# Sigmoid attention followed by a top-4 mixture of experts

A Trainium2 kernel in raw Bass, and a series of changes to it. Each change is traced through the code, then its result is given.

The kernel runs attention and routing over batches, then an expert network over blocks of 128 listed token rows. Pool gathers a block's rows from `t_rows` and scatter-adds finished rows to `out`; the tensor engine transposes and multiplies; the scalar engine makes the `hi` halves and sigmoids; the vector engine makes the `lo` halves, adds biases and writes `y_sb`. Each of these four engines has the first blocks written out straight and then enters `over_experts`, whose loops count blocks in registers. Semaphores such as `xt_mm`, `b_mm`, `xt_ready`, `y_ready`, `yo_ready` and `added` count one step per block (16 for `added`), and waits on those counts order every reuse of `xg`, `xt_hi`, `y_sb` and `y_out`.

## The inputs

The reference program's inputs, by name, type and shape:

~~~text
x: float32 [8, 256, 512]
ctx_2048: float32 [8, 256, 512]
g_xattn: float32 [1]
g_ffn: float32 [1]
L0_ffn_norm_w: float32 [512]
L0_ffn_gate_w: float32 [16, 512]
L0_ffn_gate_b: float32 [16]
L0_ffn_w1: float32 [16, 1024, 512]
L0_ffn_b1: float32 [16, 1024]
L0_ffn_w2: float32 [16, 512, 512]
L0_ffn_b2: float32 [16, 512]
~~~

## The kernel

This version passes the check below. Parts that the changes do not touch are left out, as marked.

~~~python
import math
from contextlib import ExitStack
import concourse.bass as bass
from concourse import mybir
ALU = mybir.AluOpType
ACT = mybir.ActivationFunctionType
AX = mybir.AxisListType
F32 = mybir.dt.float32
F32R = mybir.dt.float32r
I32 = mybir.dt.int32
U32 = mybir.dt.uint32
P = 128
TOPK = 4
EARLY = 3
LIMIT = 7.0
ALPHA = 1.702
SIGMOID_LIMIT = 1.0 / (1.0 + math.exp(-ALPHA * LIMIT))
EPS = 1e-5
DMA = 16
PIECE = 1024
def gated_attention_moe(nc, x, ctx_k, ctx_v, gates_in, norm_w, gate_wt, gate_b, w_cat, b_cat, out):
    T, H = x.shape
    B = ctx_v.shape[0]
    S = T // B
    E = gate_b.shape[0]
    I = H
    J = S // P
    KT = H // P
    WCOLS = w_cat.shape[2]
    W1COLS = KT * 2 * I
    NP1 = W1COLS // PIECE
    NPW = WCOLS // PIECE
    SHARE = NPW // 3
    PER_LOAD = 1
    LOADS = NPW // PER_LOAD
    BPE = T // P
    CAP = E * BPE
    MAXB = T * TOPK // P + E + 6
    MAXG = MAXB + 5
    PAIRS = J * TOPK
    t_rows = nc.dram_tensor("t_rows", [T + 2 * P, H], F32, kind="Internal").ap()
    list_rows = nc.dram_tensor("list_rows", [P * CAP, 2], F32, kind="Internal").ap()
    with ExitStack() as ctx:
        def sb(name, shape, dt=F32, stack=ctx):
            return stack.enter_context(nc.sbuf_tensor(name, shape, dt))
        def sem(name):
            return ctx.enter_context(nc.semaphore(name))
# ... lines 48 to 152 left out
        ps = [ctx.enter_context(nc.psum_tensor(f"bank{i}", [P, 512], F32)) for i in range(8)]
# ... lines 154 to 196 left out
        ht_mm, ht_hi_ready, ht_ready = sem("ht_mm"), sem("ht_hi_ready"), sem("ht_ready")
        y_mm, y_ready, yo_ready = sem("y_mm"), sem("y_ready"), sem("yo_ready")
        gate_set, index_set, added = sem("gate_set"), sem("index_set"), sem("added")
        last_set, yl_ready = sem("last_set"), sem("yl_ready")
        x_v = x.rearrange("(b j p) h -> b p j h", j=J, p=P)
# ... lines 202 to 204 left out
        t_v = t_rows[0:T, :].rearrange("(b j p) h -> b p j h", j=J, p=P)
        def wait_past(eng, s, value):
            if not isinstance(value, int) or value > 0:
                eng.wait_ge(s, value)
        def entries_of(b):
            own = max(b - (B - 3), 0) if isinstance(b, int) else 0
            return places[own], entries[own]
        def rows_of(g):
            if not isinstance(g, int):
                return xg
            return xg_second if g in (1, 4) else xg_third if g == 2 else xg
        def at(view, b):
            return view[bass.ds(b, 1)].squeeze(0) if not isinstance(b, int) else view[b]
        def last_of(eng, e):
            return eng.snap(eng.value_load(last_block[0:1, e], min_val=0, max_val=MAXB - EARLY) + EARLY)
        def over_experts(eng, block, alone=None):
            def more(e, parity, share, start, end):
                with eng.If(start < end):
                    if alone is None or share == 3:
                        with eng.Fori(start, end) as before:
                            block(e, parity, before + 1, before, False, 3)
                    else:
                        block(e, parity, start + 1, start, False, share)
                        more(e, parity, share + 1, start + 1, end)
                if alone is not None and share < 3:
                    with eng.If(end <= start):
                        for k in range(share, 3):
                            alone(e, parity, k, start)
            def expert(e, parity):
                before = last_of(eng, bass.ds(e - 1, 1))
                end = last_of(eng, bass.ds(e, 1))
                block(e, parity, before + 1, before, True, 0)
                more(e, parity, 1, before + 1, end)
            eng.wait_ge(table_ready, 1)
            more(0, 0, 3, EARLY, last_of(eng, slice(0, 1)))
            with eng.Fori(1, E - 1, 2) as e:
                expert(e, 1)
                expert(e + 1, 0)
            expert(E - 1, (E - 1) % 2)
            return last_of(eng, slice(E - 1, E))
        block_ = ctx.enter_context(nc.Block())
        @block_.sync
        def _(sp):
            def load_raw(e, parts):
                for k in parts:
                    c = slice(k * PER_LOAD * PIECE, (k + 1) * PER_LOAD * PIECE)
                    sp.dma_start(raw[:, c], w_cat[bass.ds(e, 1), :, c].squeeze(0)).then_inc(raw_in[k], DMA)
            def load_bias(e, parity):
                sp.dma_start(bias[:, parity, :], b_cat[bass.ds(e, 1), :].squeeze(0).partition_broadcast(P)
                             ).then_inc(bias_in, DMA)
            for j in range(J):
                sp.dma_start(x_sb[:, 0, j], x_v[0, :, j]).then_inc(x_in if j == J - 1 else x_tile_in, DMA)
            sp.dma_start(k_sb[:], at(k_v, 0)).then_inc(k_in, DMA)
            for dst, src in ((gate_in_sb[:], gates_in.partition_broadcast(P)),
# ... lines 259 to 263 left out
            def load_x(b):
                sp.wait_ge(x_in, DMA * b)
                sp.dma_start(x_sb[:, bass.ds(b % 4, 1)].squeeze(1), at(x_v, b)).then_inc(x_in, DMA)
            def load_k(b):
                sp.wait_ge(s_mm[KT - 1], b)
                sp.dma_start(k_sb[:], at(k_v, b)).then_inc(k_in, DMA)
            def load_v(b):
                sp.wait_ge(o_mm[J - 1], b)
                sp.dma_start(v_sb[:], at(v_v, b)).then_inc(v_in, DMA)
            def stores(b):
                sp.wait_ge(t_ready, J * (b + 1))
                sp.dma_start(at(t_v, b), t_sb[:]).then_inc(t_out, DMA)
                sp.wait_ge(base_ready, b + 1)
                sp.dma_start(at(out_v, b), base[:]).then_inc(base_out, DMA)
            for i in (1, 2, 3):
                sp.wait_ge(x_in, DMA * i)
# ... lines 280 to 289 left out
            def load_second(parts):
                for k in parts:
                    sp.wait_ge(hi_ready, (k + 1) * PER_LOAD)
                    sp.wait_ge(lo_ready, (k + 1) * PER_LOAD)
                    load_raw(1, [k])
# ... lines 295 to 319 left out
            sp.wait_ge(list_late, DMA * PAIRS * 2)
            sp.dma_start(lists[:, 0:CAP, :], list_rows.rearrange("(p c) w -> p c w", p=P)).then_inc(list_in, DMA)
            sp.wait_ge(table_ready, 1)
            def expert_loads(e, parity, last_prev):
                sp.wait_ge(y_ready, last_prev + 1)
                load_bias(e + 1, 1 - parity)
            def raw_loads(e):
                for k in range(LOADS):
                    sp.wait_ge(hi_ready, NPW * (e + 1) + (k + 1) * PER_LOAD)
                    sp.wait_ge(lo_ready, NPW * (e + 1) + (k + 1) * PER_LOAD)
                    load_raw(e + 2, [k])
            raw_loads(0)
# ... lines 332 to 343 left out
        def _(pool):
# ... lines 345 to 354 left out
            def scatter_entries(b, out=list_out):
                pool.wait_ge(entry_ready, b + 1)
                pool.sem_inc(pool_gate, 1)
                place, entry = entries_of(b)
                for j in range(J):
                    for k in range(TOPK):
                        pool.indirect_dma_start(
                            out=list_rows, out_offset=bass.IndirectOffsetOnAxis(
                                ap=place[:, j, k:k + 1].bitcast(U32), axis=0),
                            in_=entry[:, j, k, :], in_offset=None).then_inc(out, DMA)
            pool.wait_ge(pads_out, DMA)
            scatter_entries(0)
            with pool.Fori(1, B - 3) as b:
                scatter_entries(b)
            def column(n):
                return pool.value_load(block_col[0:1, bass.ds(n, 1)], min_val=0, max_val=CAP + 2)
            def gather_early(k, column_of, into, landed):
                pool.tensor_copy(first_idx[:, k:k + 1], column_of).then_inc(pool_own, 1)
                pool.wait_ge(pool_own, k + 1)
                pool.sem_inc(pool_gate, 1)
                pool.indirect_dma_start(
                    out=into[:].bitcast(F32), out_offset=None, in_=t_rows,
                    in_offset=bass.IndirectOffsetOnAxis(ap=first_idx[:, k:k + 1], axis=0)).then_inc(landed, DMA)
            def gather(g):
                c = column(g + 1)
                pool.wait_ge(gathered, DMA * (g - 3))
                pool.sem_inc(pool_gate, 1)
                pool.tensor_copy(gather_idx[:], lists[:, bass.ds(c, 1), 0]).then_inc(pool_own, 1)
                pool.wait_ge(xt_mm, 4 if isinstance(g, int) and g == 5 else g)
                pool.wait_ge(pool_own, g + 1)
                pool.sem_inc(pool_gate, 1)
                pool.indirect_dma_start(
                    out=xg[:].bitcast(F32), out_offset=None, in_=t_rows,
                    in_offset=bass.IndirectOffsetOnAxis(ap=gather_idx[:], axis=0)).then_inc(gathered, DMA)
            def send(n, listed):
                wait_past(pool, added, DMA * (n - 1))
                pool.sem_inc(pool_gate, 1)
                pool.tensor_copy(add_idx[:], listed[:, 0:1]).then_inc(index_set, 1)
                if not isinstance(n, int):
                    pool.wait_ge(gate_set, n)
                    pool.wait_ge(y_ready, n)
                    pool.sem_inc(pool_gate, 1)
                    pool.tensor_scalar(y_out[:], y_sb[:], add_gate[:, 0:1], None, ALU.mult).then_inc(yo_ready, 1)
                pool.wait_ge(index_set, n)
                pool.wait_ge(yo_ready, n)
                pool.sem_inc(pool_gate, 1)
                pool.indirect_dma_start(
                    out=out, out_offset=bass.IndirectOffsetOnAxis(ap=add_idx[:], axis=0),
                    in_=y_out[:], in_offset=None, compute_op=ALU.add).then_inc(added, DMA)
            def add_rows(n):
                listed = lists[:, bass.ds(column(n), 1), :].squeeze(1)
                pool.wait_ge(yo_ready, n - 1)
                pool.sem_inc(pool_gate, 1)
                pool.tensor_copy(add_gate[:], listed[:, 1:2]).then_inc(gate_set, 1)
                send(n, listed)
            pool.wait_ge(first_in, DMA)
            pool.wait_ge(t_out, DMA * (B - 3))
            pool.wait_ge(spare_out, 2 * DMA)
            gather_early(0, first_list[:, 0:1, 0], xg, gathered)
            gather_early(1, first_list[:, 1:2, 0], xg_third, third_in)
            scatter_entries(B - 3)
            pool.wait_ge(first_more, DMA)
            pool.wait_ge(t_out, DMA * (B - 2))
            gather_early(2, first_list[:, 2:3, 0], xg_second, second_in)
            scatter_entries(B - 2, list_late)
            scatter_entries(B - 1, list_late)
            pool.wait_ge(base_out, DMA * B)
            pool.wait_ge(list_in, DMA)
            pool.wait_ge(t_out, DMA * B)
            pool.wait_ge(xt_mm, 2)
            gather_early(3, lists[:, 2:3, 0], xg, gathered)
            send(1, first_list[:, 0, :])
            gather_early(4, lists[:, 3:4, 0], xg_second, second_in)
            pool.wait_ge(table_ready, 1)
            def block(e, parity, g, before, first, share):
                if isinstance(e, int) and e == 0:
                    gather(g + 2)
                    add_rows(before)
                else:
                    add_rows(before)
                    gather(g + 2)
            pool.sem_inc(gate_set, 2)
            gather(5)
            send(2, lists[:, 1, :])
            last = over_experts(pool, block)
            final = lists[:, bass.ds(column(last + 1), 1), :].squeeze(1)
            pool.tensor_copy(last_gate[:], final[:, 1:2]).then_inc(last_set, 1)
            pool.tensor_copy(last_idx[:], final[:, 0:1]).then_inc(last_set, 1)
            add_rows(last)
            pool.wait_ge(last_set, 2)
            pool.wait_ge(yl_ready, 1)
            pool.indirect_dma_start(
                out=out, out_offset=bass.IndirectOffsetOnAxis(ap=last_idx[:], axis=0),
                in_=y_last[:], in_offset=None, compute_op=ALU.add).then_inc(added, DMA)
            pool.wait_ge(added, DMA * (last + 1))
            pool.wait_ge(gathered, DMA * last)
            pool.wait_ge(second_in, 2 * DMA)
            pool.wait_ge(third_in, DMA)
        @block_.scalar
        def _(act):
            def split_hi(e, parity, k):
                c = slice(k * PIECE, (k + 1) * PIECE)
                act.wait_ge(raw_in[k // PER_LOAD], DMA * (e + 1))
                act.activation(w_hi[parity][:, c], raw[:, c], ACT.Copy).then_inc(hi_ready, 1)
            def roots(r):
                act.wait_ge(radicand_ready, r + 1)
                act.activation(root[:], radicand[:], ACT.Sqrt).then_inc(root_ready, 1)
            def x_of(b, j):
                if isinstance(b, int):
                    return x_sb[:, b % 4, j, :]
                return x_sb[:, bass.ds(b % 4, 1), j, :].squeeze(1)
            def q_rows(b):
                act.wait_ge(norm_ready, b + 1)
                wait_past(act, s_mm[KT - 1], b)
                for j in range(J - 1 if isinstance(b, int) and b == 0 else J):
                    ins = act.activation(q[:, j, :], x_of(b, j), ACT.Identity, scale=inverse[:, 0, j:j + 1],
                                         bias=shift[:, 0, j:j + 1])
                ins.then_inc(q_ready, 1)
            def z_rows(b):
                act.wait_ge(norm_ready, b + 3)
                wait_past(act, t_ready, J * b)
                for j in range(J):
                    act.activation(z[:, j, :], x1[:, j, :], ACT.Identity, scale=inverse[:, 1, j:j + 1],
                                   bias=shift[:, 1, j:j + 1]).then_inc(z_ready, 1)
            def base_rows(b):
                wait_past(act, base_out, DMA * b)
                for j in range(J):
                    ins = act.activation(base[:, j, :], x1[:, j, :], ACT.Identity, scale=base_scale[:, j:j + 1],
                                         bias=base_shift[:, j:j + 1])
                ins.then_inc(base_ready, 1)
            def sigmoids(b, ns):
                for n in ns:
                    act.wait_ge(s_mm[n], b + 1)
                    if n == 0:
                        wait_past(act, o_mm[J - 1], b)
                    act.activation(score[:, n, :], ps_s[n % 3][:], ACT.Sigmoid, scale=float(S) ** -0.5
                                   ).then_inc(s_sig[n], 1)
            def turned_out(b):
                wait_past(act, logit_mm, b)
                for j in range(J):
                    act.wait_ge(tt_mm, J * b + j + 1)
                    act.activation(t_t[:, j].rearrange("p k t -> p (k t)"), ps_t[j][:], ACT.Copy
                                   ).then_inc(tt_ready, 1)
            def gate_sigmoid(b):
                act.wait_ge(diff_ready, b + 1)
                act.activation(sig[:], diff[:], ACT.Sigmoid).then_inc(sig_ready, 1)
# ... lines 501 to 507 left out
            act.wait_ge(ident_ready, 1)
            act.activation(ident_r[:], ident[:], ACT.Copy).then_inc(ident_r_ready, 1)
            act.wait_ge(pool_const, 3)
            act.activation(upper_r[:], upper[:], ACT.Copy)
            act.wait_ge(dve_const, 1)
            act.activation(ones_r[:], ones[:], ACT.Copy).then_inc(count_const, 1)
            def round_(b, q_row=True, pieces=()):
                sigmoids(b, [0])
                roots(b + 1)
                z_rows(b - 1)
                sigmoids(b, range(1, KT))
                turned_out(b - 1)
                if q_row:
                    q_rows(b + 1)
                for k in pieces:
                    split_hi(0, 0, k)
                base_rows(b - 1)
                gate_sigmoid(b - 1)
# ... lines 526 to 529 left out
            round_(B - 2, pieces=range(2, 4))
            round_(B - 1, False, pieces=range(4, NPW))
            def rows_turned(g):
                act.wait_ge(xt_mm, g + 1)
                wait_past(act, b_mm, g)
                act.activation(xt_hi[:].rearrange("p k t -> p (k t)"), ps_x[:], ACT.Copy).then_inc(xt_hi_ready, 1)
            act.sem_inc(ht_ready, 1)
            def hidden_turned(g):
                act.wait_ge(ht_mm, g + 1)
                act.activation(ht_hi[:].rearrange("p k t -> p (k t)"), ps_h[:], ACT.Copy).then_inc(ht_hi_ready, 1)
            def split_some(e, parity, share, start, end):
                if share < 3 and not (isinstance(e, int) and e == E - 1):
                    for k in range(share * SHARE + start, share * SHARE + end):
                        split_hi(e + 1, 1 - parity, k)
            def gate_of_rows(g):
                act.wait_ge(a_ready, g + 1)
                act.activation(up_s[:], up_a[:], ACT.Sigmoid, scale=ALPHA).then_inc(sg_ready, 1)
            def scale_rows(n, listed):
                wait_past(act, added, DMA * (n - 1))
                act.wait_ge(y_ready, n)
                act.activation(y_out[:], y_sb[:], ACT.Copy, scale=listed[:, 1:2]).then_inc(yo_ready, 1)
            def block(e, parity, g, before, first, share):
                hidden_turned(before)
                split_some(e, parity, share, 0, SHARE // 2)
                gate_of_rows(g)
                rows_turned(g + 1)
                split_some(e, parity, share, SHARE // 2, SHARE)
            rows_turned(0)
            roots(B + 1)
            z_rows(B - 1)
            turned_out(B - 1)
            gate_of_rows(0)
            rows_turned(1)
            gate_sigmoid(B - 1)
            base_rows(B - 1)
            act.wait_ge(x1_ready, B)
            for k in range(0, NP1):
                split_hi(1, 1, k)
            hidden_turned(0)
            rows_turned(2)
            gate_of_rows(1)
            hidden_turned(1)
            scale_rows(1, first_list[:, 0, :])
            gate_of_rows(2)
            for k in range(NP1, NPW):
                split_hi(1, 1, k)
            hidden_turned(2)
            rows_turned(3)
            gate_of_rows(3)
            act.wait_ge(list_in, DMA)
            scale_rows(2, lists[:, 1, :])
            rows_turned(4)
            def alone(e, parity, share, start):
                if isinstance(e, int) and e == E - 1:
                    return
                act.wait_ge(y_mm, start)
                split_some(e, parity, share, 0, SHARE)
            last = over_experts(act, block, alone)
            hidden_turned(last)
            act.wait_ge(last_set, 1)
            act.wait_ge(y_ready, last + 1)
            act.activation(y_last[:], y_sb[:], ACT.Copy, scale=last_gate[:, 0:1]).then_inc(yl_ready, 1)
        @block_.vector
        def _(dve):
            class Own:
                def __init__(self):
                    self.base, self.k = 0, 0
                def next_round(self, base):
                    self.base, self.k = base, 0
            own = Own()
            def link(ins, gate=False):
                own.k += 1
                ins.then_inc(vec, 1)
                dve.wait_ge(vec, own.base + own.k)
                if gate:
                    dve.sem_inc(dve_gate, 1)
            dve.memset(ones[:], 1.0)
            dve.memset(carry[:].bitcast(F32), 0.0)
            dve.memset(zeros[:], 0.0).then_inc(dve_const, 1)
            def x_of(b, j):
                if isinstance(b, int):
                    return x_sb[:, b % 4, j, :]
                return x_sb[:, bass.ds(b % 4, 1), j, :].squeeze(1)
            def norm_stats(which, src, arrived=None):
                for j in range(J):
                    if arrived:
                        arrived(j)
                    ins = dve.bn_stats(stats[:, which, j, :], src(j))
                link(ins, gate=True)
                for j in range(J):
                    ins = dve.bn_aggr(mv[:, which, j, :], stats[:, which, j, :])
                link(ins)
            def q_stats(b):
                def arrived(j):
                    if isinstance(b, int) and b == 0 and j < J - 1:
                        dve.wait_ge(x_tile_in, DMA * (j + 1))
                    elif j == 0 or (isinstance(b, int) and b == 0):
                        dve.wait_ge(x_in, DMA * (b + 1))
                norm_stats(0, lambda j: x_of(b, j), arrived)
            def radicands():
                dve.tensor_scalar(radicand[:, 0, :], mv[:, 0, :, 1], EPS, None, ALU.add)
                link(dve.tensor_scalar(radicand[:, 1, :], mv[:, 1, :, 1], EPS, None, ALU.add))
                dve.scalar_tensor_tensor(out=radicand[:, 2, :], in0=radicand[:, 1, :], scalar=EPS,
                                         in1=mv[:, 1, :, 1], op0=ALU.mult, op1=ALU.add).then_inc(radicand_ready, 1)
            def inverses(r, only_q=False):
                dve.wait_ge(root_ready, r + 1)
                link(dve.reciprocal(inverse[:], root[:]))
                wait_past(dve, q_ready, min(r, B) if isinstance(r, int) else r)
                dve.scalar_tensor_tensor(out=shift[:], in0=mv[:, :, :, 0], scalar=-1.0, in1=inverse[:, 0:2, :],
                                         op0=ALU.mult, op1=ALU.mult).then_inc(norm_ready, 1)
                if only_q:
                    return
# ... lines 642 to 660 left out
            def token_rows(b):
                wait_past(dve, t_out, DMA * b)
                wait_past(dve, tt_mm, J * b)
                for j in range(J):
                    dve.wait_ge(z_ready, J * b + j + 1)
                    dve.scalar_tensor_tensor(out=t_sb[:, j, :], in0=z[:, j, :], scalar=rrms[:, j:j + 1],
                                             in1=norm_w_bc[:], op0=ALU.mult, op1=ALU.mult).then_inc(t_ready, 1)
            def choose(b, floor=None, experts=2):
                dve.wait_ge(logit_mm, b + 1)
                if floor is not None:
# ... lines 671 to 705 left out
            def enter(b):
# ... lines 707 to 715 left out
                dve.scalar_tensor_tensor(out=entries_of(b)[0][:], in0=col_i[:], scalar=float(1 - P * CAP),
                                         in1=spread[:], op0=ALU.mult, op1=ALU.add).then_inc(entry_ready, 1)
                dve.tensor_scalar(tok_f[:], tok_f[:], float(S), None, ALU.add)
                for j in range(J):
# ... lines 720 to 722 left out
                ins.then_inc(carry_ready, 1)
            def split_lo(e, parity, k):
                c = slice(k * PIECE, (k + 1) * PIECE)
                dve.wait_ge(hi_ready, NPW * e + k + 1)
                dve.tensor_tensor(w_lo[parity][:, c], raw[:, c], w_hi[parity][:, c].bitcast(F32), ALU.subtract
                                  ).then_inc(lo_ready, 1)
# ... lines 729 to 746 left out
            for b in range(2):
# ... lines 748 to 750 left out
                if b == 0:
                    dve.tensor_scalar(q[:, J - 1, :], x_of(0, J - 1), mv[:, 0, J - 1, 0:1], inverse[:, 0, J - 1:J],
                                      ALU.subtract, ALU.mult).then_inc(q_tile_ready, 1)
                    lists_and_counters()
            q_stats(2)
            dve.wait_ge(const_in, 4 * DMA)
            dve.wait_ge(tanh_ready, 1)
            link(dve.tensor_scalar(minus_tanh[:], tanh_g[:], -1.0, None, ALU.mult))
            def round_(b, q_stat=True, enters=True, pieces=(), floor=None):
                attended(b - 1)
                radicands()
# ... lines 762 to 783 left out
            def rows_lo(g):
                dve.wait_ge(xt_hi_ready, g + 1)
                dve.tensor_tensor(xt_lo[:].rearrange("p k t -> p (k t)"), ps_x[:],
                                  xt_hi[:].rearrange("p k t -> p (k t)").bitcast(F32), ALU.subtract
                                  ).then_inc(xt_ready, 1)
            def hidden_lo(g):
                dve.wait_ge(ht_hi_ready, g + 1)
                dve.tensor_tensor(ht_lo[:].rearrange("p k t -> p (k t)"), ps_h[:],
                                  ht_hi[:].rearrange("p k t -> p (k t)").bitcast(F32), ALU.subtract
                                  ).then_inc(ht_ready, 1)
            def out_rows(g, parity):
                dve.wait_ge(y_mm, g + 1)
                wait_past(dve, yo_ready, g)
                dve.tensor_tensor(y_sb[:], ps_y[:], bias[:, parity, 2 * I:], ALU.add).then_inc(y_ready, 1)
            def split_some(e, parity, share, start, end):
                if share < 3 and not (isinstance(e, int) and e == E - 1):
                    for k in range(share * SHARE + start, share * SHARE + end):
                        split_lo(e + 1, 1 - parity, k)
            def gate_rows(g, parity):
                if isinstance(g, int) and g > 0:
                    dve.wait_ge(hid_ready, g)
                dve.wait_ge(a_mm, g + 1)
                dve.tensor_tensor(up_a[:], ps_a[:], bias[:, parity, 0:I], ALU.add).then_inc(a_ready, 1)
            def linear_rows(g, parity):
                dve.wait_ge(b_mm, g + 1)
                dve.scalar_tensor_tensor(out=up_b[:], in0=ps_b[:], scalar=1.0, in1=bias[:, parity, I:2 * I],
                                         op0=ALU.add, op1=ALU.add).then_inc(b_read, 1)
            def clip_rows(g):
                dve.wait_ge(b_read, g + 1)
                link(dve.tensor_scalar(up_b[:], up_b[:], 1.0 + LIMIT, 1.0 - LIMIT, ALU.min, ALU.max))
            def mix_rows(g):
                dve.wait_ge(sg_ready, g + 1)
                link(dve.scalar_tensor_tensor(out=up_u[:], in0=up_s[:], scalar=SIGMOID_LIMIT, in1=up_b[:],
                                              op0=ALU.min, op1=ALU.mult))
                dve.wait_ge(a_ready, g + 1)
                dve.scalar_tensor_tensor(out=hid[:], in0=up_a[:], scalar=LIMIT, in1=up_u[:],
                                         op0=ALU.min, op1=ALU.mult).then_inc(hid_ready, 1)
            def block(e, parity, g, before, first, share):
                own.next_round(dve.snap(g * links_b + (start_b - 4 * links_b)))
                hidden_lo(before)
                if first:
                    dve.wait_ge(bias_in, DMA * (e + 1))
                gate_rows(g, parity)
                linear_rows(g, parity)
                rows_lo(g + 1)
                clip_rows(g)
                mix_rows(g)
                out_rows(before, 1 - parity if first else parity)
                split_some(e, parity, share, 0, SHARE)
            def alone(e, parity, share, start):
                split_some(e, parity, share, 0, SHARE)
            attended(B - 2)
# ... lines 836 to 856 left out
            weigh(B - 1)
            split_lo(1, 1, 0)
            enter(B - 1)
            clip_rows(0)
# ... lines 861 to 863 left out
            hidden_lo(0)
            split_lo(1, 1, 1)
            split_lo(1, 1, 2)
            dve.wait_ge(base_ready, B)
            split_lo(1, 1, 3)
            rows_lo(2)
            clip_rows(1)
            mix_rows(1)
            out_rows(0, 0)
            dve.wait_ge(bias_in, 2 * DMA)
            gate_rows(2, 1)
            hidden_lo(1)
            linear_rows(2, 1)
            split_lo(1, 1, NPW - 2)
            dve.wait_ge(base_out, DMA * B)
            split_lo(1, 1, NPW - 1)
            clip_rows(2)
            mix_rows(2)
            out_rows(1, 0)
            hidden_lo(2)
            rows_lo(3)
            dve.wait_ge(count_mm, 1)
            link(dve.tensor_scalar(n_f[:], ps_r[:, 0:E], float(P - 1), None, ALU.add))
            link(dve.tensor_copy(n_i[:], n_f[:]))
            link(dve.tensor_scalar(n_i[:], n_i[:], P.bit_length() - 1, None, ALU.logical_shift_right))
            link(dve.tensor_copy(n_f[:], n_i[:]))
            link(dve.tensor_tensor(n_f[:], n_f[:], least[:], ALU.max))
            link(dve.tensor_tensor_scan(n_end[:], ones[:, 0:E], n_f[:], 0.0, ALU.mult, ALU.add))
            link(dve.tensor_scalar(n_end[:, 0:1], n_end[:, 0:1], 1.0, None, ALU.add))
            link(dve.tensor_scalar(skip[:], n_end[:], -1.0 - EARLY, None, ALU.add))
            dve.tensor_copy(last_block[:], skip[:])
            link(dve.tensor_scalar(n_f[:], n_f[:], -1.0, float(BPE), ALU.mult, ALU.add))
            link(dve.tensor_scalar(n_f[:, 0:1], n_f[:, 0:1], 1.0, None, ALU.add))
            link(dve.scalar_tensor_tensor(out=passed[:], in0=n_end[:], scalar=iota_p[:, 0:1], in1=n_f[:],
                                          op0=ALU.is_le, op1=ALU.mult))
            link(dve.tensor_reduce(col_p[:], passed[:, 0:E - 1], AX.X, ALU.add))
            dve.scalar_tensor_tensor(out=col_p[:], in0=col_p[:], scalar=-1.0, in1=iota_p[:],
                                     op0=ALU.add, op1=ALU.add).then_inc(col_ready, 1)
            gate_rows(3, 0)
            dve.wait_ge(col_mm, 1)
            dve.tensor_copy(block_col[0:1, 4:], ps_g[0:1, 3:MAXG]).then_inc(table_ready, 1)
            linear_rows(3, 0)
            rows_lo(4)
            clip_rows(3)
            mix_rows(3)
            out_rows(2, 1)
            start_b = own.base + own.k
            links_b = 2
            last = over_experts(dve, block, alone)
            hidden_lo(last)
            out_rows(last, (E - 1) % 2)
        @block_.tensor
        def _(pe):
            def scores(b, ns):
                for n in ns:
                    if n == 0:
                        pe.wait_ge(q_ready, b + 1)
                        if isinstance(b, int) and b == 0:
                            pe.wait_ge(q_tile_ready, 1)
                        pe.wait_ge(k_in, DMA * (b + 1))
# ... lines 924 to 931 left out
            def attend(b, j):
                if j == 0:
                    pe.wait_ge(v_in, DMA * (b + 1))
                    wait_past(pe, x1_ready, b)
                for n in range(KT):
                    pe.wait_ge(s_sig[n], b + 1)
                    ins = pe.matmul(ps_o[j][:], v_sb[:, n, j * P:(j + 1) * P], score[:, n, :],
                                    start=n == 0, stop=n == KT - 1)
                ins.then_inc(o_mm[j], 1)
            def turn_t(b):
                for j in range(J):
                    pe.wait_ge(t_ready, J * b + j + 1)
                    wait_past(pe, tt_ready, J * b)
                    for k in range(KT):
                        ins = pe.transpose(ps_t[j][:, k * P:(k + 1) * P].bitcast(F32R), t_sb_r[:, j, k * P:(k + 1) * P], ident_r[:])
                    ins.then_inc(tt_mm, 1)
            def router(b, total=False):
                wait_past(pe, logit_read, b)
                pe.wait_ge(carry_ready, b + 1)
                if total:
                    pe.matmul(ps_r[:, 2 * J * E:2 * J * E + E], ones_r[:], carry[:], start=True, stop=True)
                for j in range(J):
                    pe.wait_ge(tt_ready, J * b + j + 1)
                    for k in range(KT):
                        ins = pe.matmul(ps_r[:, j * E:(j + 1) * E], t_t[:, j, k, :], gate_wt_sb[:, k, :],
                                        start=k == 0, stop=k == KT - 1)
                ins.then_inc(logit_mm, 1)
            def ranks(b):
                pe.wait_ge(chosen_ready, b + 1)
                pe.wait_ge(carry_ready, b + 1)
                for j in range(J):
                    o = ps_r[:, (J + j) * E:(J + j + 1) * E]
                    pe.matmul(o, upper_r[:], chosen[:, j, :], start=True, stop=False)
                    for i in range(j):
                        pe.matmul(o, ones_r[:], chosen[:, i, :], start=False, stop=False)
                    ins = pe.matmul(o, ones_r[:], carry[:], start=False, stop=True)
                ins.then_inc(rank_mm, 1)
# ... lines 969 to 974 left out
            pe.wait_ge(count_const, 1)
            def round_(b, before=True):
                scores(b, [0])
                if before:
                    ranks(b - 2)
                scores(b, range(1, KT))
                turn_t(b - 1)
                attend(b, 0)
                router(b - 1)
                attend(b, 1)
# ... lines 985 to 987 left out
            def turn(dst, src):
                for k in range(KT):
                    c = slice(k * P, (k + 1) * P)
                    ins = pe.transpose(dst[:, c], src[:, c], ident_r[:])
                return ins
            def turn_rows(g):
                if isinstance(g, int) and g in (1, 4):
                    pe.wait_ge(second_in, DMA * (1 if g == 1 else 2))
                elif isinstance(g, int) and g == 2:
                    pe.wait_ge(third_in, DMA)
                else:
                    pe.wait_ge(gathered, DMA * ({0: 1, 3: 2}.get(g, g - 2) if isinstance(g, int) else g - 2))
                wait_past(pe, xt_ready, g)
                turn(ps_x[:].bitcast(F32R), rows_of(g)).then_inc(xt_mm, 1)
            def turn_hidden(g):
                pe.wait_ge(hid_ready, g + 1)
                pe.wait_ge(ht_ready, g + 1)
                turn(ps_h[:].bitcast(F32R), hid_r).then_inc(ht_mm, 1)
            def product(dst, hi, lo, wh, wl, col, step):
                n = 0
                for k in range(KT):
                    c = slice(col + k * step, col + k * step + 512)
                    for lhs, rhs in ((hi, wh), (hi, wl), (lo, wh)):
                        ins = pe.matmul(dst[:], lhs[:, k, :], rhs[:, c], start=n == 0, stop=n == 3 * KT - 1)
                        n += 1
                return ins
            def down(g, parity):
                pe.wait_ge(ht_ready, g + 2)
                wait_past(pe, y_ready, g)
                product(ps_y, ht_hi, ht_lo, w_hi[parity], w_lo[parity], W1COLS, H).then_inc(y_mm, 1)
            def gate_product(g, parity):
                pe.wait_ge(xt_ready, g + 1)
                wait_past(pe, a_ready, g)
                product(ps_a, xt_hi, xt_lo, w_hi[parity], w_lo[parity], 0, 2 * I).then_inc(a_mm, 1)
            def linear_product(g, parity):
                wait_past(pe, b_read, g)
                product(ps_b, xt_hi, xt_lo, w_hi[parity], w_lo[parity], I, 2 * I).then_inc(b_mm, 1)
            def block(e, parity, g, before, first, share):
                if first:
                    pe.wait_ge(hi_ready, NPW * e + NP1)
                    pe.wait_ge(lo_ready, NPW * e + NP1)
                gate_product(g, parity)
                turn_hidden(before)
                linear_product(g, parity)
                turn_rows(g + 1)
                down(before, 1 - parity if first else parity)
                if first:
                    pe.wait_ge(hi_ready, NPW * (e + 1))
                    pe.wait_ge(lo_ready, NPW * (e + 1))
            def keep_clock_up(count):
                for _ in range(count):
                    pe.matmul(ps_g[:], ident_r[:], w_hi[0][:, 0:512], start=True, stop=True)
            scores(B - 2, [0])
            ranks(B - 4)
            scores(B - 2, range(1, KT))
            turn_t(B - 3)
            attend(B - 2, 0)
# ... lines 1045 to 1051 left out
            router(B - 2, total=True)
            turn_rows(0)
            attend(B - 1, 1)
            ranks(B - 2)
# ... lines 1056 to 1058 left out
            linear_product(0, 0)
            keep_clock_up(9)
            turn_t(B - 1)
            router(B - 1)
            turn_rows(1)
            keep_clock_up(6)
            gate_product(1, 0)
            ranks(B - 1)
            linear_product(1, 0)
            turn_hidden(0)
            turn_rows(2)
            pe.wait_ge(carry_ready, B + 1)
            pe.matmul(ps_r[:, 0:E], ones_r[:], carry[:], start=True, stop=True).then_inc(count_mm, 1)
            keep_clock_up(4)
            pe.wait_ge(hi_ready, NPW)
            pe.wait_ge(lo_ready, NPW)
            down(0, 0)
            pe.wait_ge(hi_ready, NPW + NP1)
            pe.wait_ge(lo_ready, NPW + NP1)
            gate_product(2, 1)
            turn_hidden(1)
            linear_product(2, 1)
            down(1, 0)
            keep_clock_up(4)
            turn_hidden(2)
            turn_rows(3)
            keep_clock_up(4)
            pe.wait_ge(hi_ready, 2 * NPW)
            pe.wait_ge(lo_ready, 2 * NPW)
            down(2, 1)
            gate_product(3, 0)
            pe.wait_ge(col_ready, 1)
            pe.matmul(ps_g[0:1, 0:P], col_p[:], ident[:], start=True, stop=True).then_inc(col_mm, 1)
            linear_product(3, 0)
            turn_rows(4)
            last = over_experts(pe, block)
            keep_clock_up(2)
            turn_hidden(last)
            keep_clock_up(6)
            down(last, (E - 1) % 2)
def kernel(**inputs):
    import numpy as np
# ... lines 1101 to 1107 left out
    B, S, H = x.shape
# ... lines 1109 to 1125 left out
    args = [nc.dram_tensor(k, v.shape, mybir.dt.from_np(v.dtype), kind="ExternalInput").ap()
            for k, v in arrays.items()]
    out = nc.dram_tensor("out_rows", [B * S + 256, H], F32, kind="ExternalOutput").ap()
# ... lines 1129 to 1132 left out
~~~

## The check

Each version is built for the chip and then run in the instruction-level simulator with its race detector on. The run must end, and the outputs must be finite and agree with the reference within bounds. A version can fail by a data race (a PSUM bank conflict among them), a semaphore race, a deadlock, NaN or inf, wrong values, a read of memory that it has not written, or a refusal by the build. The simulator fills memory that was never written with NaN and refuses most reads of bytes that still belong to an earlier tile.

## Change 1, to the kernel above

~~~diff
--- before.py
+++ after.py
@@ -217,7 +217,7 @@
             return view[bass.ds(b, 1)].squeeze(0) if not isinstance(b, int) else view[b]
         def last_of(eng, e):
             return eng.snap(eng.value_load(last_block[0:1, e], min_val=0, max_val=MAXB - EARLY) + EARLY)
-        def over_experts(eng, block, alone=None):
+        def over_experts(eng, block, alone=None, start=EARLY):
             def more(e, parity, share, start, end):
                 with eng.If(start < end):
                     if alone is None or share == 3:
@@ -236,7 +236,7 @@
                 block(e, parity, before + 1, before, True, 0)
                 more(e, parity, 1, before + 1, end)
             eng.wait_ge(table_ready, 1)
-            more(0, 0, 3, EARLY, last_of(eng, slice(0, 1)))
+            more(0, 0, 3, start, last_of(eng, slice(0, 1)))
             with eng.Fori(1, E - 1, 2) as e:
                 expert(e, 1)
                 expert(e + 1, 0)
@@ -401,6 +401,14 @@
                 pool.indirect_dma_start(
                     out=out, out_offset=bass.IndirectOffsetOnAxis(ap=add_idx[:], axis=0),
                     in_=y_out[:], in_offset=None, compute_op=ALU.add).then_inc(added, DMA)
+            def send_second(listed):
+                pool.tensor_copy(last_idx[:], listed[:, 0:1]).then_inc(index_set, 1)
+                pool.wait_ge(index_set, 2)
+                pool.wait_ge(yo_ready, 2)
+                pool.sem_inc(pool_gate, 1)
+                pool.indirect_dma_start(
+                    out=out, out_offset=bass.IndirectOffsetOnAxis(ap=last_idx[:], axis=0),
+                    in_=y_last[:], in_offset=None, compute_op=ALU.add).then_inc(added, DMA)
             def add_rows(n):
                 listed = lists[:, bass.ds(column(n), 1), :].squeeze(1)
                 pool.wait_ge(yo_ready, n - 1)
@@ -423,20 +431,18 @@
             pool.wait_ge(t_out, DMA * B)
             pool.wait_ge(xt_mm, 2)
             gather_early(3, lists[:, 2:3, 0], xg, gathered)
+            gather_early(4, lists[:, 3:4, 0], xg_second, second_in)
             send(1, first_list[:, 0, :])
-            gather_early(4, lists[:, 3:4, 0], xg_second, second_in)
+            send_second(first_list[:, 2, :])
+            send(3, first_list[:, 1, :])
             pool.wait_ge(table_ready, 1)
+            pool.sem_inc(gate_set, 3)
+            gather(5)
+            gather(6)
             def block(e, parity, g, before, first, share):
-                if isinstance(e, int) and e == 0:
-                    gather(g + 2)
-                    add_rows(before)
-                else:
-                    add_rows(before)
-                    gather(g + 2)
-            pool.sem_inc(gate_set, 2)
-            gather(5)
-            send(2, lists[:, 1, :])
-            last = over_experts(pool, block)
+                add_rows(before)
+                gather(g + 2)
+            last = over_experts(pool, block, start=EARLY + 1)
             final = lists[:, bass.ds(column(last + 1), 1), :].squeeze(1)
             pool.tensor_copy(last_gate[:], final[:, 1:2]).then_inc(last_set, 1)
             pool.tensor_copy(last_idx[:], final[:, 0:1]).then_inc(last_set, 1)
@@ -544,10 +550,10 @@
             def gate_of_rows(g):
                 act.wait_ge(a_ready, g + 1)
                 act.activation(up_s[:], up_a[:], ACT.Sigmoid, scale=ALPHA).then_inc(sg_ready, 1)
-            def scale_rows(n, listed):
-                wait_past(act, added, DMA * (n - 1))
+            def scale_rows(n, listed, into, sent):
+                wait_past(act, added, DMA * sent)
                 act.wait_ge(y_ready, n)
-                act.activation(y_out[:], y_sb[:], ACT.Copy, scale=listed[:, 1:2]).then_inc(yo_ready, 1)
+                act.activation(into[:], y_sb[:], ACT.Copy, scale=listed[:, 1:2]).then_inc(yo_ready, 1)
             def block(e, parity, g, before, first, share):
                 hidden_turned(before)
                 split_some(e, parity, share, 0, SHARE // 2)
@@ -569,15 +575,15 @@
             rows_turned(2)
             gate_of_rows(1)
             hidden_turned(1)
-            scale_rows(1, first_list[:, 0, :])
+            scale_rows(1, first_list[:, 0, :], y_out, 0)
             gate_of_rows(2)
             for k in range(NP1, NPW):
                 split_hi(1, 1, k)
             hidden_turned(2)
+            scale_rows(2, first_list[:, 2, :], y_last, 0)
             rows_turned(3)
+            scale_rows(3, first_list[:, 1, :], y_out, 2)
             gate_of_rows(3)
-            act.wait_ge(list_in, DMA)
-            scale_rows(2, lists[:, 1, :])
             rows_turned(4)
             def alone(e, parity, share, start):
                 if isinstance(e, int) and e == E - 1:
@@ -874,13 +880,13 @@
             gate_rows(2, 1)
             hidden_lo(1)
             linear_rows(2, 1)
-            split_lo(1, 1, NPW - 2)
-            dve.wait_ge(base_out, DMA * B)
-            split_lo(1, 1, NPW - 1)
             clip_rows(2)
             mix_rows(2)
             out_rows(1, 0)
+            split_lo(1, 1, NPW - 2)
             hidden_lo(2)
+            dve.wait_ge(base_out, DMA * B)
+            split_lo(1, 1, NPW - 1)
             rows_lo(3)
             dve.wait_ge(count_mm, 1)
             link(dve.tensor_scalar(n_f[:], ps_r[:, 0:E], float(P - 1), None, ALU.add))
@@ -899,6 +905,7 @@
             link(dve.tensor_reduce(col_p[:], passed[:, 0:E - 1], AX.X, ALU.add))
             dve.scalar_tensor_tensor(out=col_p[:], in0=col_p[:], scalar=-1.0, in1=iota_p[:],
                                      op0=ALU.add, op1=ALU.add).then_inc(col_ready, 1)
+            out_rows(2, 1)
             gate_rows(3, 0)
             dve.wait_ge(col_mm, 1)
             dve.tensor_copy(block_col[0:1, 4:], ps_g[0:1, 3:MAXG]).then_inc(table_ready, 1)
@@ -906,7 +913,6 @@
             rows_lo(4)
             clip_rows(3)
             mix_rows(3)
-            out_rows(2, 1)
             start_b = own.base + own.k
             links_b = 2
             last = over_experts(dve, block, alone)
@@ -1079,10 +1085,9 @@
             turn_hidden(1)
             linear_product(2, 1)
             down(1, 0)
-            keep_clock_up(4)
             turn_hidden(2)
+            keep_clock_up(12)
             turn_rows(3)
-            keep_clock_up(4)
             pe.wait_ge(hi_ready, 2 * NPW)
             pe.wait_ge(lo_ready, 2 * NPW)
             down(2, 1)
~~~

Pool sends three blocks before its loop, the second through `y_last` and `last_idx`, and enters `over_experts` at `EARLY + 1`, with scalar, vector and tensor work reordered to match. Two things are to be checked: whether Pool's early sends, `gather(5)`, `gather(6)` and later loop start cover each block exactly once, and whether `scale_rows(3, ...)` can get `y_ready` and `added` without waiting on its own successors.

Before its loop Pool issues `send(1, ...)`, `send_second(first_list[:, 2, :])` and `send(3, first_list[:, 1, :])`. Blocks 1 and 2 were gathered into `xg_second` and `xg_third` from those same columns 2 and 1, so blocks 0, 1 and 2 are sent. `gather_early` covers blocks 0 to 4, and `gather(5)` and `gather(6)` bring `pool_own` to 7, as `gather(6)` asks. `gate_set` is raised to 3. The loop enters with `before` = 4: `add_rows(4)` makes `gate_set` and `index_set` 4, and `gather(g + 2)` is `gather(7)`. No block is missed or repeated.

`scale_rows(3, ...)` needs `added` 32, from two DMAs that need `yo_ready` 1 and 2, given by scalar instructions ahead of it. It needs `y_ready` 3 from `out_rows(2, 1)`, which now stands before `gate_rows(3, 0)`. The last scalar result that the vector engine awaits before it is `rows_turned(3)`, for `rows_lo(3)`, and that precedes `scale_rows(3, ...)`. `down(2, 1)` needs splits also queued earlier on both engines. Nothing waits on a successor.

Verdict: it passes the check.

Result: the version passed the check.

## Change 2, on top of change 1

~~~diff
--- before.py
+++ after.py
@@ -390,11 +390,6 @@
                 wait_past(pool, added, DMA * (n - 1))
                 pool.sem_inc(pool_gate, 1)
                 pool.tensor_copy(add_idx[:], listed[:, 0:1]).then_inc(index_set, 1)
-                if not isinstance(n, int):
-                    pool.wait_ge(gate_set, n)
-                    pool.wait_ge(y_ready, n)
-                    pool.sem_inc(pool_gate, 1)
-                    pool.tensor_scalar(y_out[:], y_sb[:], add_gate[:, 0:1], None, ALU.mult).then_inc(yo_ready, 1)
                 pool.wait_ge(index_set, n)
                 pool.wait_ge(yo_ready, n)
                 pool.sem_inc(pool_gate, 1)
@@ -409,12 +404,12 @@
                 pool.indirect_dma_start(
                     out=out, out_offset=bass.IndirectOffsetOnAxis(ap=last_idx[:], axis=0),
                     in_=y_last[:], in_offset=None, compute_op=ALU.add).then_inc(added, DMA)
-            def add_rows(n):
+            def set_gate(n):
                 listed = lists[:, bass.ds(column(n), 1), :].squeeze(1)
                 pool.wait_ge(yo_ready, n - 1)
                 pool.sem_inc(pool_gate, 1)
                 pool.tensor_copy(add_gate[:], listed[:, 1:2]).then_inc(gate_set, 1)
-                send(n, listed)
+                return listed
             pool.wait_ge(first_in, DMA)
             pool.wait_ge(t_out, DMA * (B - 3))
             pool.wait_ge(spare_out, 2 * DMA)
@@ -440,13 +435,14 @@
             gather(5)
             gather(6)
             def block(e, parity, g, before, first, share):
-                add_rows(before)
+                listed = set_gate(before)
                 gather(g + 2)
+                send(before, listed)
             last = over_experts(pool, block, start=EARLY + 1)
             final = lists[:, bass.ds(column(last + 1), 1), :].squeeze(1)
             pool.tensor_copy(last_gate[:], final[:, 1:2]).then_inc(last_set, 1)
             pool.tensor_copy(last_idx[:], final[:, 0:1]).then_inc(last_set, 1)
-            add_rows(last)
+            send(last, set_gate(last))
             pool.wait_ge(last_set, 2)
             pool.wait_ge(yl_ready, 1)
             pool.indirect_dma_start(
@@ -554,11 +550,17 @@
                 wait_past(act, added, DMA * sent)
                 act.wait_ge(y_ready, n)
                 act.activation(into[:], y_sb[:], ACT.Copy, scale=listed[:, 1:2]).then_inc(yo_ready, 1)
+            def scale_added(n):
+                act.wait_ge(added, DMA * (n - 1))
+                act.wait_ge(gate_set, n)
+                act.wait_ge(y_ready, n)
+                act.activation(y_out[:], y_sb[:], ACT.Copy, scale=add_gate[:, 0:1]).then_inc(yo_ready, 1)
             def block(e, parity, g, before, first, share):
                 hidden_turned(before)
                 split_some(e, parity, share, 0, SHARE // 2)
                 gate_of_rows(g)
                 rows_turned(g + 1)
+                scale_added(before)
                 split_some(e, parity, share, SHARE // 2, SHARE)
             rows_turned(0)
             roots(B + 1)
@@ -585,13 +587,17 @@
             scale_rows(3, first_list[:, 1, :], y_out, 2)
             gate_of_rows(3)
             rows_turned(4)
+            hidden_turned(3)
+            gate_of_rows(4)
+            rows_turned(5)
             def alone(e, parity, share, start):
                 if isinstance(e, int) and e == E - 1:
                     return
                 act.wait_ge(y_mm, start)
                 split_some(e, parity, share, 0, SHARE)
-            last = over_experts(act, block, alone)
+            last = over_experts(act, block, alone, start=EARLY + 1)
             hidden_turned(last)
+            scale_added(last)
             act.wait_ge(last_set, 1)
             act.wait_ge(y_ready, last + 1)
             act.activation(y_last[:], y_sb[:], ACT.Copy, scale=last_gate[:, 0:1]).then_inc(yl_ready, 1)
@@ -1085,9 +1091,10 @@
             turn_hidden(1)
             linear_product(2, 1)
             down(1, 0)
+            keep_clock_up(4)
             turn_hidden(2)
-            keep_clock_up(12)
             turn_rows(3)
+            keep_clock_up(4)
             pe.wait_ge(hi_ready, 2 * NPW)
             pe.wait_ge(lo_ready, 2 * NPW)
             down(2, 1)
~~~

The loop's scaling of `y_sb` into `y_out` moves from Pool to the scalar engine, Pool gathers between `set_gate` and `send`, and the scalar engine peels one block off its loop. Two things are to be checked: whether the waits of `scale_added`, `gather` and `send` form no cycle across engines, and whether the peeled calls plus `start=EARLY + 1` give every block its scalar steps exactly once.

With `before` = n, Pool runs `set_gate(n)` after `yo_ready` n - 1, then `gather(n + 3)`, which needs `xt_mm` n + 3, that is `turn_rows(n + 2)`. The tensor engine reaches that turn in its own block with `before` = n, needing `gather(n + 2)` and vector results such as `rows_lo(n + 1)`, all from the previous round. `scale_added(n)` needs `gate_set` n from `set_gate(n)`, `added` at `DMA * (n - 1)` from earlier sends, and `y_ready` n from `out_rows(n - 1)`, in the previous vector round. Within the round, `yo_ready` n is needed by `send(n)`, after the gather, and by the vector engine's `out_rows(n)`, and none of the waits above follows from either. Each wait points to an earlier round or to a step of the same round that does not follow from the waiter, so no cycle forms.

Ahead of its loop the scalar engine runs `hidden_turned` 0 to 3, `gate_of_rows` 0 to 4, `rows_turned` 0 to 5 and scalings 1 to 3. From `before` = 4 it continues with 4, 5, 6 and `scale_added(4)`. Expert 0's blocks have `share` 3, so no split is lost. `hidden_turned(last)`, `scale_added(last)` and the final scaling into `y_last` close the sequence.

Verdict: it passes the check.

Result: the version passed the check.

## Change 3, on top of change 1

~~~diff
--- before.py
+++ after.py
@@ -913,6 +913,7 @@
             rows_lo(4)
             clip_rows(3)
             mix_rows(3)
+            out_rows(2, 1)
             start_b = own.base + own.k
             links_b = 2
             last = over_experts(dve, block, alone)
@@ -1085,9 +1086,10 @@
             turn_hidden(1)
             linear_product(2, 1)
             down(1, 0)
+            keep_clock_up(4)
             turn_hidden(2)
-            keep_clock_up(12)
             turn_rows(3)
+            keep_clock_up(4)
             pe.wait_ge(hi_ready, 2 * NPW)
             pe.wait_ge(lo_ready, 2 * NPW)
             down(2, 1)
~~~

The vector engine gains a call of `out_rows(2, 1)` after `mix_rows(3)`, beside the earlier one, and the tensor engine's `keep_clock_up` calls are split around `turn_hidden(2)` and `turn_rows(3)`. Two things are to be checked: whether each value of `y_ready` stands for one new block in `y_sb`, and whether every write of `y_sb` is ordered after the scalar engine's read in `scale_rows(3, ...)`.

The first `out_rows(2, 1)` raises `y_ready` from 2 to 3. The second asks for `y_mm` 3 and `yo_ready` 2, both already met, writes block 2 into `y_sb` again and raises `y_ready` to 4. Block 3 is written only at the end of the vector engine's first loop block, which raises it to 5. Pool's first `add_rows` in `over_experts` has n = 4, and its wait for `y_ready` 4 is meant for block 3. The repeated call meets it. Pool's other waits, `gate_set` 4, `added` 48 and the earlier `xt_mm` 6, do not depend on block 3's `out_rows`. So `pool.tensor_scalar(y_out[:], y_sb[:], ...)` reads `y_sb` unordered with that write.

The repeated write itself asks only for `yo_ready` 2, while `scale_rows(3, ...)` makes it 3. However, `mix_rows(3)` before it needs `sg_ready` 4 from `gate_of_rows(3)`, queued behind `scale_rows(3, ...)`; the Trainium skill's PSUM page calls the scalar queue strict FIFO. That order holds. The extra count leaves a data race on `y_sb`.

Verdict: it fails with a data race.

Result: the version failed with a data race.

~~~text
RaceCondition: Single-core race (core 0)
READ(y_sb) without proper synchronization with prior op WRITE(y_sb) which is DVE instruction #475, but this READ is only synchronized with DVE instructions through #467.
Prior Instruction I-3151 : DVE TensorTensor wait:S[yo_ready]>=R[DVE_DVE_more_fori_3116_i_snap_3119] out=[dt.float32@y_sb_set:[[512, 128], [1, 512]]] in=[dt.float32@bank3_set:[[512, 128], [1, 512]], dt.float32@bias_set+1024:[[3072, 128], [1, 512]]] op=AluOpType.add  update:S[y_ready]++1
[cut]
~~~

## Change 4, on top of change 2

~~~diff
--- before.py
+++ after.py
@@ -911,7 +911,6 @@
             link(dve.tensor_reduce(col_p[:], passed[:, 0:E - 1], AX.X, ALU.add))
             dve.scalar_tensor_tensor(out=col_p[:], in0=col_p[:], scalar=-1.0, in1=iota_p[:],
                                      op0=ALU.add, op1=ALU.add).then_inc(col_ready, 1)
-            out_rows(2, 1)
             gate_rows(3, 0)
             dve.wait_ge(col_mm, 1)
             dve.tensor_copy(block_col[0:1, 4:], ps_g[0:1, 3:MAXG]).then_inc(table_ready, 1)
@@ -919,6 +918,7 @@
             rows_lo(4)
             clip_rows(3)
             mix_rows(3)
+            out_rows(2, 1)
             start_b = own.base + own.k
             links_b = 2
             last = over_experts(dve, block, alone)
@@ -1040,8 +1040,8 @@
                     pe.wait_ge(lo_ready, NPW * e + NP1)
                 gate_product(g, parity)
                 turn_hidden(before)
+                turn_rows(g + 1)
                 linear_product(g, parity)
-                turn_rows(g + 1)
                 down(before, 1 - parity if first else parity)
                 if first:
                     pe.wait_ge(hi_ready, NPW * (e + 1))
@@ -1091,10 +1091,9 @@
             turn_hidden(1)
             linear_product(2, 1)
             down(1, 0)
-            keep_clock_up(4)
             turn_hidden(2)
+            keep_clock_up(12)
             turn_rows(3)
-            keep_clock_up(4)
             pe.wait_ge(hi_ready, 2 * NPW)
             pe.wait_ge(lo_ready, 2 * NPW)
             down(2, 1)
~~~

The vector engine's `out_rows(2, 1)` moves after `mix_rows(3)`, the tensor engine's `block` runs `turn_rows(g + 1)` before `linear_product(g, parity)`, and early `keep_clock_up` calls merge. Two things are to be checked: whether `xt_hi` and `xt_lo` hold until `linear_product(g, parity)` has read them, and whether `out_rows(2, 1)` is reachable without scalar work queued behind `scale_rows(3, ...)`.

`rows_turned(g + 1)`, which rewrites `xt_hi`, waits for `b_mm` g + 1, and `linear_product(g, parity)` gives that increment on its last matmul. `rows_lo(g + 1)`, which rewrites `xt_lo`, follows through `xt_hi_ready` g + 2. Both operands hold with the turn moved ahead.

The scalar queue runs `rows_turned(3)`, `scale_rows(3, first_list[:, 1, :], y_out, 2)`, `gate_of_rows(3)`, `rows_turned(4)`. `scale_rows(3, ...)` waits for `y_ready` 3; `out_rows(0, 0)` and `out_rows(1, 0)` give 2, and the third is `out_rows(2, 1)`. On the vector engine that call now stands behind `rows_lo(4)`, `clip_rows(3)` and `mix_rows(3)`. `rows_lo(4)` waits for `xt_hi_ready` 5; `rows_turned` 0 to 3 give 4, and the fifth is `rows_turned(4)`.

`rows_turned(4)` sits behind `scale_rows(3, ...)` in a queue that the Trainium skill's PSUM page calls strict FIFO. The scalar engine waits for the vector engine's `out_rows(2, 1)`, and the vector engine waits for the scalar engine's `rows_turned(4)`. The circle is closed, and the run deadlocks.

Verdict: it deadlocks.

Result: the version deadlocked.

~~~text
DeadlockException: Deadlock detected!
simulate(): machine quiescent with 9 timeline(s) still parked — deadlock:
  Core 0: ACT waits for DVE, DVE waits for ACT.
  The program has branches, so an instruction said to be still to come may never run.
  Core 0: ACT is stuck at I-1730 (Activation, kernel.py:552): y_ready (Sem184) is 2 and must be >= 3. DVE I-3181 (TensorTensor, kernel.py:809) would add 1, but comes 7 instructions after I-3170, where DVE is stuck; 14 more instructions would add to it.
  Core 0: DVE is stuck at I-3170 (TensorTensor, kernel.py:798): xt_hi_ready (Sem172) is 4 and must be >= 5. ACT I-1735 (Activation, kernel.py:537) would add 1, but comes 3 instructions after I-1730, where ACT is stuck; 14 more instructions would add to it.
[cut]
~~~
